# A change to a kernel

A Trainium2 kernel in raw Bass. Each change is traced through the code before it is run; then its result is given, and at the end why.

## The inputs

From the reference program:

~~~python
kernel_name = 'mk_gnn_ffn_d2_gnn_r16_b7a4e7'
~~~

The reference program's inputs, by name, type and shape:

~~~text
x: float32 [6250, 256]
src: int32 [100000]
dst: int32 [100000]
edge_attr_64: float32 [100000, 64]
L0_gnn_W_fc: float32 [256, 256]
L0_gnn_W_e: float32 [64, 256]
L0_gnn_attn_h: float32 [8, 32]
L0_gnn_attn_e: float32 [8, 32]
L0_gnn_attn_t: float32 [8, 32]
L0_gnn_bias: float32 [8, 32]
L0_ffn_sW1: float32 [256, 256]
L0_ffn_sb1: float32 [256]
L0_ffn_sW2: float32 [256, 128]
L0_ffn_sb2: float32 [128]
L0_ffn_sW3: float32 [128, 256]
L0_ffn_sb3: float32 [256]
L0_ffn_eW1: float32 [4, 256, 128]
L0_ffn_eb1: float32 [4, 128]
L0_ffn_eW2: float32 [4, 128, 64]
L0_ffn_eb2: float32 [4, 64]
L0_ffn_eW3: float32 [4, 64, 256]
L0_ffn_eb3: float32 [4, 256]
L0_ffn_gW: float32 [256, 4]
L0_ffn_gb: float32 [4]
L1_gnn_W_src: float32 [256, 256]
L1_gnn_gamma: float32 [256]
L1_gnn_beta: float32 [256]
L1_ffn_router_w: float32 [32, 256]
L1_ffn_router_b: float32 [32]
L1_ffn_W1: float32 [32, 256, 64]
L1_ffn_b1: float32 [32, 64]
L1_ffn_W2: float32 [32, 64, 256]
L1_ffn_b2: float32 [32, 256]
~~~

## The kernel

This version passes the check below. Parts that the changes do not touch are left out, as marked.

~~~python
from contextlib import ExitStack, contextmanager
import concourse.bass as bass
from concourse import mybir
fp32 = mybir.dt.float32
bf16 = mybir.dt.bfloat16
i32 = mybir.dt.int32
u32 = mybir.dt.uint32
ALU = mybir.AluOpType
ACT = mybir.ActivationFunctionType
AX = mybir.AxisListType
P = 125
N, E, D = 6250, 100000, 256
NT = N // P
# ... lines 14 to 18 left out
KD = D // 128
# ... lines 20 to 22 left out
NE, EH = 32, 64
# ... lines 24 to 33 left out
SKIP = 4000000
GT = 2
GC = GT * P
ds = bass.ds
# ... lines 38 to 45 left out
def hold(eng, sem, value, pace):
    eng.wait_ge(sem, value)
    eng.sem_inc(pace, 1)
# ... lines 49 to 74 left out
def program(nc, x, src, dst, edge_attr, W_fc, W_e, attn_h, attn_e, attn_t, bias, sW1, sb1, sW2, sb2, sW3, sb3,
            eW1, eb1, eW2, eb2, eW3, eb3, gW, gb, W_src, gamma, beta, router_w, router_b, W1, b1, W2, b2, out):
    ctx = ExitStack()
# ... lines 78 to 86 left out
    RSUMD = dram("sums_by_rank", (RB * 128 + 1, D))
    XND = dram("normed_rows", (N, D))
    SORTD = dram("rows_by_expert", (TL * 128, PW))
    with ctx:
        def sb(stack, name, shape, dt=fp32):
            return stack.enter_context(nc.sbuf_tensor(name, shape, dt))
        def ps(stack, name, shape, dt=fp32):
            return stack.enter_context(nc.psum_tensor(name, shape, dt))
        current = []
        def sem(name):
            current[-1][1].append(current[-1][0].enter_context(nc.semaphore(name)))
            return current[-1][1][-1]
        def gather_sem(name):
            return ctx.enter_context(nc.semaphore(name))
# ... lines 101 to 107 left out
                    def _(sp):
                        for a, b in runs(sorted(one.num for one in current[-1][1])):
                            sp.sem_clear(range(a, b))
                current.pop()
        def sems(name, n):
            return [sem(f"{name}{k}") for k in range(n)]
        sem.gather = lambda name, n=1: [gather_sem(f"{name}{k}") for k in range(n)]
        pace = {e: ctx.enter_context(nc.semaphore(f"pace_{e}")) for e in ("pe", "act", "dve", "pool", "sp")}
        MEAN = sb(ctx, "MEAN", [P, NT])
        RSTD = sb(ctx, "RSTD", [P, NT])
        ST = sb(ctx, "ST", [P, NT * 6])
        ident = sb(ctx, "ident", [128, 128])
        iota = sb(ctx, "iota", [128, 128])
        below = sb(ctx, "below", [128, 128])
        ones = sb(ctx, "ones", [1, 128])
        epsc = sb(ctx, "epsc", [128, 1])
        RDEG = sb(ctx, "RDEG", [P, NT])
        FIRSTI = sb(ctx, "FIRSTI", [128, NT], i32)
        RANKI = sb(ctx, "RANKI", [128, NT], i32)
# ... lines 127 to 133 left out
        X = GX[0:P, 0:NT * D]
        xm_in, bi_in = sem.gather("xm_in", len(XPARTS)), sem.gather("bias_in")[0]
        with ExitStack() as early:
            a_in = sem.gather("arows", GS)
# ... lines 138 to 140 left out
            with phase():
                constants(nc, sem, ident, iota, below, ones, epsc, FIRSTI, RANKI)
                front(nc, sb, ps, sem, sems, x, src, dst, edge_attr, W_fc, attn_h, attn_t, W_e, attn_e, GX, a_in, ident,
# ... lines 144 to 146 left out
            with phase(), ExitStack() as s:
                ACC = sb(s, "ACC0", [128, KD * NR])
                attend(nc, sb, ps, sem, sems, pace, FT, PRED, CONTU, WHOLE, GX, a_in, ident, iota, SRCT, RELT, GOES, BASEI, ACC,
                       F, ffn_weights(F, sW1, sb1, sW2, sb2, sW3, sb3, eW1, eb1, eW2, eb2, eW3, eb3, gW, gb), GE,
                       (x, X, xm_in, bias, F["BI"], bi_in))
                rank_rows(nc, sb, ps, sem, sems, pace, "a", ident, None, ACC, RSUMD)
            with phase():
                gated_experts(nc, sb, ps, sem, sems, RSUMD, RANKI, XND, F, xm_in, bi_in, X, ST, MEAN, RSTD, ident, ones, epsc,
                              SORTD)
        with phase(), ExitStack() as s:
# ... lines 157 to 174 stand in the diff
    with nc.Block() as block:
        @block.gpsimd
        def _(pool):
            nc.gpsimd.memset(ident[:, :], 0.0).then_inc(set0, 1)
            nc.gpsimd.memset(below[:, :], 1.0).then_inc(set0, 1)
            nc.gpsimd.memset(ones[:, :], 1.0)
            nc.gpsimd.memset(epsc[:, :], EPS)
            nc.gpsimd.memset(FIRSTI[:, :], SKIP)
            nc.gpsimd.memset(RANKI[:, :], RB * 128)
            nc.gpsimd.iota(iota[:, :], pattern=[[1, 128]], base=0, channel_multiplier=0,
                           allow_small_or_imprecise_dtypes=True)
            pool.wait_ge(set0, 2)
            nc.gpsimd.affine_select(out=ident[:, :], in_=ident[:, :], compare_op=ALU.not_equal, fill=1.0,
                                    base=0, pattern=[[-1, 128]], channel_multiplier=1)
            nc.gpsimd.affine_select(out=below[:, :], in_=below[:, :], compare_op=ALU.is_gt, fill=0.0,
                                    base=0, pattern=[[1, 128]], channel_multiplier=-1)
def norm_stats(nc, sb, sem, tag, X, ST, MEAN, RSTD, epsc, rows=False):
    stats_done, sd_done = sem(f"stats_done_{tag}"), sem(f"sd_done_{tag}")
    with ExitStack() as s:
        MV = sb(s, f"MV{tag}", [P, NT, 2])
        SD = sb(s, f"SD{tag}", [P, NT])
        with nc.Block() as block:
            @block.vector
            def _(dve):
# ... lines 199 to 206 left out
                nc.vector.tensor_copy(MEAN[:, :], MV[:, :, 0]).then_inc(stats_done, 1)
# ... lines 208 to 210 left out
            def _(act):
                act.wait_ge(stats_done, 1)
                nc.scalar.activation(SD[:, :], MV[:, :, 1], ACT.Sqrt, bias=epsc[0:P, :]).then_inc(sd_done, 1)
def row_stats(nc, ST, X, i):
    nc.vector.bn_stats(ST[:, ds(i * 6, 6)], X[:, ds(i * D, D)])
def front(nc, sb, ps, sem, sems, x, src, dst, edge_attr, W_fc, attn_h, attn_t, W_e, attn_e, GX, a_in, ident, iota, below,
# ... lines 217 to 221 left out
    NGR = NT // GT
# ... lines 223 to 228 left out
    with ExitStack() as s:
        X = GX[0:P, 0:NT * D]
# ... lines 231 to 233 left out
        MV = sb(s, "MVa", [P, NT, 2])
        SD = sb(s, "SDa", [P, NT])
# ... lines 236 to 253 left out
        XNB = sb(s, "xn", [128, 2 * GT * D])
        XNT = sb(s, "xnT", [128, 2 * GT * KD * P])
        xn = [XNB[0:P, k * GT * D:(k + 1) * GT * D].rearrange("p (m d) -> p m d", d=D) for k in range(2)]
# ... lines 257 to 277 left out
        pT = ps(s, "pT", [128, 512])
# ... lines 279 to 283 left out
        idx_set, ld, q_in, w_in, we_in = sem("idx_set"), sem("dst_in"), sem("src_in"), sem("w_in"), sem("we_in")
# ... lines 285 to 290 left out
        xn_ready, xn_T, xT_ready = sem("xn_ready"), sem("xn_T"), sem("xT_ready")
        f_ready, row_ready, stored = sem("f_ready"), sem("row_ready"), sems("row_stored", 2)
        e_in, e_T, e_copied = sems("attr_in", ER), sems("attr_T", 2), sems("attr_Tcopied", 2)
        sc_ready, v_ready = sem("edge_scores"), sem("edge_scores_kept")
# ... lines 295 to 603 left out
                def norm(g):
                    if g >= 2:
                        dve.wait_ge(xn_T, g - 1)
                    for m in range(GT):
                        i = g * GT + m
                        nc.vector.tensor_scalar(xn[g % 2][:, m, :], X[:, i * D:(i + 1) * D], MEAN[:, i:i + 1],
                                                RSTD[:, i:i + 1], ALU.subtract, ALU.mult).then_inc(xn_ready, 1)
# ... lines 611 to 725 left out
    RW = D + H0
# ... lines 727 to 734 left out
        SC = sb(s, "SCT", [EP, H0, UT])
# ... lines 736 to 763 left out
        pL = ps(s, "apL", [128, 512])
# ... lines 765 to 771 left out
        e_ready, u_ready, v_ready, x_ready = sem("scores_T"), sem("scores_U"), sem("scores_less_max"), sem("scores_exp")
# ... lines 773 to 1038 left out
                    nc.vector.tensor_tensor(R["sb"][:, :], ends_of(GQ), XA[:, 1, :], ALU.mult)
# ... lines 1040 to 1121 left out
    K = 8
# ... lines 1123 to 1145 left out
            def _(pool):
                for t in range(ES):
                    g, m = divmod(t, K)
                    if m == 0 and g >= R:
                        pool.wait_ge(prod[last_bank(g)], g // R * 2 + g % R // 2)
                    pool.indirect_dma_start(G[g % R][m][:, :], None, TABLE[:, :],
                                            bass.IndirectOffsetOnAxis(ap=SRCT[:, t:t + 1], axis=0)
                                            ).then_inc(g_in[g % R][m], 16)
# ... lines 1154 to 1205 left out
    K = 7
# ... lines 1207 to 1209 left out
        pT = [ps(s, f"pRT{tag}{k}", [128, 512]) for k in range(K)]
        W = sb(s, f"RWT{tag}", [128, KD, D])
        w_in = sem(f"rank_w_in_{tag}")
        c_ready, t_ready, r_ready, r_out = (sems(f"col_ready_{tag}", K), sems(f"rank_T_{tag}", K),
                                            sems(f"rrow_ready_{tag}", K), sems(f"rrow_out_{tag}", K))
# ... lines 1215 to 1242 left out
            def _(dve):
                for k in range(K):
                    dve.sem_inc(r_ready[k], 1)
                with dve.Fori(0, RB // K) as g:
                    for k in range(K):
                        hold(dve, t_ready[k], g + 2, pace["dve"])
                        hold(dve, r_out[k], g * 16 + 16, pace["dve"])
                        nc.vector.tensor_copy(row[k][:, :], pT[k][:, 0:D]).then_inc(r_ready[k], 1)
# ... lines 1251 to 1289 left out
def gated_experts(nc, sb, ps, sem, sems, RSUMD, RANKI, XND, F, x_in, bi_in, X, ST, MEAN, RSTD, ident, ones, epsc, SORTD):
# ... lines 1291 to 1296 left out
    with ExitStack() as s:
        S1, S2, S3, E1, E2, E3, OB3, GW, GBB, B1, B2, C1, C2, SEL, PADT, BI = (F[n] for n in (
            "S1", "S2", "S3", "E1", "E2", "E3", "OB3", "GW", "GBB", "B1", "B2", "C1", "C2", "SEL", "PADT", "BI"))
        Y = [sb(s, f"Y{k}", [128, YC * D]) for k in range(2)]
        MV = [sb(s, f"MVm{k}", [P, NT, 2]) for k in range(2)]
        SD = [sb(s, f"SDm{k}", [P, NT]) for k in range(2)]
        NROW = [sb(s, f"nrow{k}", [P, XC * D]) for k in range(2)]
        y_in, y_free = sem.gather("y_in", 2), sem("y_free")
# ... lines 1305 to 1307 left out
        xn = [sb(s, f"fxn{k}", [P, D]) for k in range(GT)]
        xT = [sb(s, f"fxT{k}", [128, KD, GC]) for k in range(2)]
# ... lines 1310 to 1316 left out
        r_ = {n: sb(s, f"gred_{n}", [P, GT]) for n in ("mx", "sum", "v1", "v2", "d", "e", "f", "t")}
        pT = ps(s, "fpT", [128, 512])
# ... lines 1319 to 1322 left out
        xn_ready, t_ready, x_ready = sem("fxn_ready"), sem("fxT_psum"), sem("fxT_ready")
        l_ready, w_ready, wt_ready, wt_copied, wb_ready, ex_ready, gx_ready = (
            sem("glogits"), sem("gweights"), sem("gwT"), sem("gwT_copied"), sem("gw_spread"), sem("gexp"), sem("gexp_in"))
        e2_ready, e2w_ready, o_ready, x_done = sem("e2_ready"), sem("e2w_ready"), sems("fout", GT), sem("x_updated")
        o_read, l_read = sems("fout_read", GT), sem("glogits_read")
# ... lines 1328 to 1330 left out
        bank = [n % 3 for n in range(NM)]
        per = [bank.count(b) for b in range(3)]
        def gather(pool, q):
            if q >= 2:
                pool.wait_ge(y_free, q - 1)
            for m in range(YC):
                i = q * YC + m
                pool.indirect_dma_start(Y[q % 2][:, m * D:(m + 1) * D], None, RSUMD[:, :],
                                        bass.IndirectOffsetOnAxis(ap=RANKI[:, i:i + 1], axis=0)
                                        ).then_inc(y_in[q % 2], 16)
        NGR = NT // GT
        with nc.Block() as block:
# ... lines 1343 to 1355 left out
            def _(pool):
                for q in range(NY):
                    gather(pool, q)
# ... lines 1359 to 1414 left out
                def normed(g):
                    for m in range(GT):
                        i = g * GT + m
                        nc.vector.tensor_scalar(xn[m][:, :], X[:, ds(i * D, D)], MEAN[:, ds(i, 1)],
                                                RSTD[:, ds(i, 1)], ALU.subtract, ALU.mult).then_inc(xn_ready, 1)
# ... lines 1420 to 1424 left out
                    nc.vector.tensor_reduce(r_["mx"][:, :], g_["l"][:, :, :], AX.X, ALU.max)
# ... lines 1426 to 1500 left out
                def normed(g, k):
                    act.wait_ge(t_ready, g + 1)
                    nc.scalar.activation(xT[k][:, :, :].rearrange("p c (k q) -> p k c q", q=P),
                                         pT[:, 0:GT * KD * P].rearrange("p (k c q) -> p k c q", c=KD, q=P),
                                         ACT.Copy).then_inc(x_ready, 1)
# ... lines 1506 to 1554 left out
            def _(pe):
# ... lines 1556 to 1561 left out
                def turn(g):
                    pe.wait_ge(xn_ready, g * GT + GT)
                    for m in range(GT):
                        for c in range(KD):
                            last = nc.tensor.transpose(pT[:, (m * KD + c) * P:(m * KD + c + 1) * P],
                                                       xn[m][:, c * 128:(c + 1) * 128], ident[0:P, 0:P])
                    last.then_inc(t_ready, 1)
# ... lines 1569 to 1585 left out
                def rest(g, k, more):
                    def mid(n, pairs):
# ... lines 1588 to 1590 left out
                        last.then_inc(m_ready[bank[n]], 1)
# ... lines 1592 to 1610 left out
                    pe.wait_ge(m_read[bank[KD + NG]], g * per[bank[KD + NG]] + (KD + NG) // 3 + 2)
                    for m in range(GT):
                        pe.wait_ge(o_read[m], g + 1)
                        o = pO[m][0:P, 0:D]
                        a = slice(m * P, (m + 1) * P)
                        nc.tensor.matmul(o, h2[:, a], S3[:, :], start=True, stop=False)
                        nc.tensor.matmul(o, wT[k][:, a], OB3[:, :], start=False, stop=False)
                    pe.wait_ge(e2w_ready, g + 1)
                    for m in range(GT):
                        a = slice(m * P, (m + 1) * P)
                        for b in range(NB):
# ... lines 1622 to 1787 stand in the diff
        FIRST = sb(s, "FIRSTM", [P, NE * NT])
        xn = [sb(s, f"rxn{k}", [P, GT, D]) for k in range(2)]
# ... lines 1790 to 1796 stand in the diff
        CTL = sb(s, "CTL", [P, NE])
        OFFS = sb(s, "OFFS", [P, NE])
        UNE = sb(s, "UNE", [P, NE])
# ... lines 1800 to 1832 stand in the diff
                    pool.indirect_dma_start(SORTD[:, :], bass.IndirectOffsetOnAxis(ap=POSI[:, i:i + 1], axis=0),
# ... lines 1834 to 1839 stand in the diff
                    nc.scalar.activation(PAY[0:P, g * GT:(g + 1) * GT, 0:D],
# ... lines 1841 to 1938 stand in the diff
                nc.vector.tensor_scalar(TLS[:, :], TLS[:, :], 0.5 - 1.0 / 256, None, ALU.subtract)
                dve.drain()
                nc.vector.tensor_scalar(TLS[:, :], TLS[:, :], 12582912.0, None, ALU.add)
                dve.drain()
                nc.vector.tensor_scalar(TLS[:, :], TLS[:, :], 12582912.0, None, ALU.subtract)
                dve.drain()
                nc.vector.tensor_tensor_scan(CTL[:, :], UNE[:, :], TLS[:, :], 0.0, ALU.mult, ALU.add)
                dve.drain()
                nc.vector.tensor_tensor(OFFS[:, :], CTL[:, :], TLS[:, :], ALU.subtract)
                dve.drain()
                nc.vector.tensor_scalar(OFFS[:, :], OFFS[:, :], 128.0, 1.0, ALU.mult, ALU.subtract)
# ... lines 1950 to 1958 left out
                dve.wait_ge(id_set, 6)
                nc.vector.tensor_copy(POSI[0:P, :], POSF[:, :]).then_inc(pos_ready, 1)
# ... lines 1961 to 1975 left out
def expert_tiles(nc, sb, ps, sem, sems, SORTD, put, TE1, TE2, M1, b1, M2, ident, out):
    S = 4
# ... lines 1978 to 1983 left out
        xn = [sb(s, f"sxn{k}", [128, D]) for k in range(S)]
        xT = [sb(s, f"sxT{k}", [128, KD * 128]) for k in range(2)]
# ... lines 1986 to 1988 left out
        pT = [ps(s, f"spT{k}", [128, 512]) for k in range(2)]
# ... lines 1990 to 1995 left out
        xn_ready, t_ready, x_ready = sem("sxn_ready"), sem("sxT_psum"), sem("sxT_ready")
# ... lines 1997 to 2000 left out
            def _(sp):
                sp.dma_start(B1B[:, :], b1.rearrange("e h -> (e h)").partition_broadcast(128)).then_inc(b_in, 16)
                sp.wait_ge(put, 16 * NT)
                for j in range(TL):
                    if j >= TS:
                        sp.wait_ge(o_ready, j - TS + 1)
                    sp.dma_start(T[j % TS][:, :], SORTD[j * 128:(j + 1) * 128, :]).then_inc(t_in[j % TS], 16)
                sp.wait_ge(b_in, 16)
            @block.gpsimd
            def _(pool):
                for j in range(TL):
                    pool.wait_ge(o_ready, j + 1)
                    pool.indirect_dma_start(out[:, :], bass.IndirectOffsetOnAxis(ap=ID[j % S][:, :], axis=0),
                                            O[j % S][:, :], None, bounds_check=N - 1, oob_is_err=False).then_inc(out_done[j % S], 16)
                for k in range(S):
                    pool.wait_ge(out_done[k], 16 * ((TL - k + S - 1) // S))
# ... lines 2017 to 2087 left out
                def norm(j):
                    dve.wait_ge(t_in[j % TS], 16 * (j // TS + 1))
                    if j >= S:
                        dve.wait_ge(t_ready, j - S + 1)
                    v = T[j % TS]
                    nc.vector.tensor_scalar(xn[j % S][:, :], v[:, 0:D], v[:, D:D + 1], v[:, D + 1:D + 2],
                                            ALU.subtract, ALU.mult).then_inc(xn_ready, 1)
# ... lines 2095 to 2137 left out
~~~

## The check

Each version is built for the chip and then run in the instruction-level simulator with its race detector on. The run must end, and the outputs must be finite and agree with the reference within bounds. A version can fail by a data race, a semaphore race, a deadlock, NaN or inf, wrong values, a read of memory that it has not written, or a refusal by the build. The simulator fills memory that was never written with NaN and refuses most reads of bytes that still belong to an earlier tile.

## Change 1, to the kernel above

~~~diff
--- before.py
+++ after.py
@@ -157,18 +157,16 @@
             ACC = sb(s, "ACC1", [128, KD * NR])
             sum_segments(nc, sb, ps, sem, sems, pace, "b", XND, iota, SRCT, RELT, BASEI, ACC)
             rank_rows(nc, sb, ps, sem, sems, pace, "b", ident, W_src, ACC, RSUMD)
-        M1 = sb(ctx, "M1", [128, KD, NE * EH])
-        M2 = sb(ctx, "M2", [EH + 1, NE, D])
-        with phase():
-            mean_layer(nc, sb, ps, sem, sems, pace, RSUMD, RANKI, RDEG, gamma, beta, W1, W2, b2, M1, M2, X, ST, MEAN, RSTD,
-                       ident, epsc)
         PAY = sb(ctx, "PAY", [128, NT, PW])
         POSI = sb(ctx, "POSI", [128, NT], i32)
         TE1 = sb(ctx, "TE1", [1, TL], i32)
         TE2 = sb(ctx, "TE2", [1, TL], i32)
+        Z = sb(ctx, "Z", [128, KD * N])
+        M1 = Z[:, 0:KD * NE * EH].rearrange("p (k n) -> p k n", k=KD)
+        M2 = Z[0:EH + 1, KD * NE * EH:KD * NE * EH + NE * D].rearrange("h (e d) -> h e d", d=D)
         with phase():
-            norm_stats(nc, sb, sem, "d", X, ST, MEAN, RSTD, epsc)
-            put = route_tokens(nc, sb, ps, sem, sems, router_w, router_b, X, MEAN, RSTD, ident, iota, below, ones, PAY, POSI, TE1, TE2, SORTD)
+            put = mean_route(nc, sb, ps, sem, sems, RSUMD, RANKI, RDEG, gamma, beta, W1, W2, b2, Z, M1, M2, X, ST, MEAN, RSTD,
+                             ident, iota, below, epsc, router_w, router_b, PAY, POSI, TE1, TE2, SORTD)
             expert_tiles(nc, sb, ps, sem, sems, SORTD, put, TE1, TE2, M1, b1, M2, ident, out)
 def constants(nc, sem, ident, iota, below, ones, epsc, FIRSTI, RANKI):
     set0 = sem("const_set")
@@ -1622,166 +1620,134 @@
                             last = nc.tensor.matmul(pO[m][0:P, 0:D], e2w[:, b, a], E3[:, b, :], start=False, stop=(b == NB - 1))
                         last.then_inc(o_ready[m], 1)
                 unrolled(NGR, 2, lambda c, k, i: first(c, k), lambda c, k, i, more: rest(c, k, more))
-def mean_layer(nc, sb, ps, sem, sems, pace, RSUMD, RANKI, RDEG, gamma, beta, W1, W2, b2, M1, M2, X, ST, MEAN,
-               RSTD, ident, epsc):
+def mean_route(nc, sb, ps, sem, sems, RSUMD, RANKI, RDEG, gamma, beta, W1, W2, b2, Z, M1, M2, X, ST, MEAN, RSTD, ident, iota,
+               below, epsc, router_w, router_b, PAY, POSI, TE1, TE2, SORTD):
     K = 5
+    NGR = NT // GT
+    CH = 5
+    ZC = Z[:, :].rearrange("p (c n) -> p c n", c=KD)
     with ExitStack() as s:
         GA = sb(s, "GA", [128, KD])
         BE = sb(s, "BE", [128, KD])
-        Z = sb(s, "Z", [128, KD, N])
-        BST = sb(s, "BST", [128, KD, NT, 6])
         BMV = sb(s, "BMV", [128, KD, 2])
-        NMR = sb(s, "NMR", [P, NT])
-        nmr = sem("mean_over_sd")
         SC = sb(s, "SC", [128, KD])
         SH = sb(s, "SH", [128, KD])
-        Y = [sb(s, f"mY{k}", [128, K * D]) for k in range(2)]
-        xn = [sb(s, f"mxn{k}", [P, D]) for k in range(K)]
-        z = [sb(s, f"mz{k}", [P, D]) for k in range(K)]
-        zr = [sb(s, f"zr{k}", [128, KD, P]) for k in range(K)]
-        pT = [ps(s, f"mpT{k}", [128, 512]) for k in range(K)]
-        w_in, y_in, y_free = sem("bn_w_in"), sem.gather("my_in", 2), sems("my_free", 2)
-        x_ready, z_ready, t_ready, b_read = (sems("mxn_ready", K), sems("mz_ready", K), sems("mz_T", K),
-                                             sems("mz_copied", K))
-        with nc.Block() as block:
-            @block.sync
-            def _(sp):
-                sp.dma_start(GA[:, :], gamma.rearrange("(k p) -> p k", p=128), allow_slow_non_contiguous=True).then_inc(w_in, 16)
-                sp.dma_start(BE[:, :], beta.rearrange("(k p) -> p k", p=128), allow_slow_non_contiguous=True).then_inc(w_in, 16)
-                n = 32
-                for k in range(KD):
-                    for q in range(4):
-                        a = slice(q * NE // 4, (q + 1) * NE // 4)
-                        sp.dma_start(M1[:, k, :].rearrange("p (e h) -> p e h", h=EH)[:, a, :],
-                                     W1[a, k * 128:(k + 1) * 128, :].rearrange("e p h -> p e h")).then_inc(w_in, 16)
-                        n += 16
-                sp.dma_start(M2[0:EH, :, :], W2.rearrange("e h d -> h e d")).then_inc(w_in, 16)
-                sp.dma_start(M2[EH:EH + 1, :, :], b2.rearrange("(o e) d -> o e d", o=1)).then_inc(w_in, 16)
-                sp.wait_ge(w_in, n + 32)
-            @block.gpsimd
-            def _(pool):
-                for q in range(NT // K):
-                    if q >= 2:
-                        pool.wait_ge(y_free[q % 2], q // 2)
-                    for m in range(K):
-                        i = q * K + m
-                        pool.indirect_dma_start(Y[q % 2][:, m * D:(m + 1) * D], None, RSUMD[:, :],
-                                                bass.IndirectOffsetOnAxis(ap=RANKI[:, i:i + 1], axis=0)
-                                                ).then_inc(y_in[q % 2], 16)
-            @block.vector
-            def _(dve):
-                nc.vector.scalar_tensor_tensor(NMR[:, :], MEAN[:, :], -1.0, RSTD[:, :], ALU.mult, ALU.mult).then_inc(nmr, 1)
-                def columns(q):
-                    for m in range(K):
-                        dve.wait_ge(b_read[m], q + 2)
-                        for c in range(KD):
-                            i = q * K + m
-                            nc.vector.bn_stats(BST[:, c, i, :], Z[:, c, i * P:(i + 1) * P])
-                for q in range(NT // K):
-                    dve.wait_ge(y_in[q % 2], 16 * K * (q // 2 + 1))
-                    for m in range(K):
-                        i = q * K + m
-                        dve.wait_ge(x_ready[m], q + 1)
-                        last = nc.vector.scalar_tensor_tensor(z[m][:, :], Y[q % 2][0:P, m * D:(m + 1) * D], RDEG[:, i:i + 1],
-                                                              xn[m][:, :], ALU.mult, ALU.add)
-                        last.then_inc(z_ready[m], 1)
-                    dve.wait_ge(z_ready[K - 1], q + 1)
-                    dve.sem_inc(y_free[q % 2], 1)
-                    if q:
-                        columns(q - 1)
-                columns(NT // K - 1)
-            @block.scalar
-            def _(act):
-                act.wait_ge(nmr, 1)
-                def normed(q):
-                    for m in range(K):
-                        i = q * K + m
-                        if q:
-                            act.wait_ge(z_ready[m], q)
-                        nc.scalar.activation(xn[m][:, :], X[:, i * D:(i + 1) * D], ACT.Identity, bias=NMR[:, i:i + 1],
-                                             scale=RSTD[:, i:i + 1]).then_inc(x_ready[m], 1)
-                normed(0)
-                for q in range(NT // K):
-                    for m in range(K):
-                        i = q * K + m
-                        act.wait_ge(t_ready[m], q + 1)
-                        nc.scalar.activation(Z[:, :, i * P:(i + 1) * P], pT[m][:, 0:2 * P].rearrange("p (c q) -> p c q", c=KD),
-                                             ACT.Copy).then_inc(b_read[m], 1)
-                    if q + 1 < NT // K:
-                        normed(q + 1)
-            @block.tensor
-            def _(pe):
-                for m in range(K):
-                    pe.sem_inc(b_read[m], 1)
-                for g in range(NT // K):
-                    for m in range(K):
-                        pe.wait_ge(z_ready[m], g + 1)
-                        pe.wait_ge(b_read[m], g + 1)
-                        for c in range(KD):
-                            last = nc.tensor.transpose(pT[m][:, c * P:(c + 1) * P], z[m][:, c * 128:(c + 1) * 128],
-                                                       ident[0:P, 0:P])
-                        last.then_inc(t_ready[m], 1)
-        agg, sq = sem("bn_agg"), sem("bn_sqrt")
-        with nc.Block() as block:
-            @block.vector
-            def _(dve):
-                for c in range(KD):
-                    nc.vector.bn_aggr(BMV[:, c, :], BST[:, c, :, :].rearrange("p g f -> p (g f)"))
-                dve.drain()
-                nc.vector.tensor_copy(SH[:, :], BMV[:, :, 1]).then_inc(agg, 1)
-                dve.wait_ge(sq, 1)
-                nc.vector.reciprocal(SC[:, :], SC[:, :])
-                dve.drain()
-                nc.vector.tensor_tensor(SC[:, :], SC[:, :], GA[:, :], ALU.mult)
-                dve.drain()
-                nc.vector.tensor_tensor(SH[:, :], BMV[:, :, 0], SC[:, :], ALU.mult)
-                dve.drain()
-                nc.vector.tensor_tensor(SH[:, :], BE[:, :], SH[:, :], ALU.subtract)
-            @block.scalar
-            def _(act):
-                act.wait_ge(agg, 1)
-                nc.scalar.activation(SC[:, :], SH[:, :], ACT.Sqrt, bias=epsc[:, :]).then_inc(sq, 1)
-        zr_ready, zt_ready, zx_done = sems("zr_ready", K), sems("zT_psum", K), sems("z_added", K)
-        with nc.Block() as block:
-            @block.scalar
-            def _(act):
-                for m in range(K):
-                    act.sem_inc(zt_ready[m], 1)
-                with act.Fori(0, NT // K) as g:
-                    for m in range(K):
-                        hold(act, zt_ready[m], g + 1, pace["act"])
-                        for c in range(KD):
-                            last = nc.scalar.activation(zr[m][:, c, :], Z[:, c, ds((g * K + m) * P, P)], ACT.Relu,
-                                                        bias=SH[:, c:c + 1], scale=SC[:, c:c + 1])
-                        last.then_inc(zr_ready[m], 1)
-            @block.tensor
-            def _(pe):
-                for m in range(K):
-                    pe.sem_inc(zx_done[m], 1)
-                with pe.Fori(0, NT // K) as g:
-                    for m in range(K):
-                        hold(pe, zr_ready[m], g + 1, pace["pe"])
-                        hold(pe, zx_done[m], g + 1, pace["pe"])
-                        nc.tensor.matmul(pT[m][:, D:D + 128], ident[:, :], ident[:, :], start=True, stop=True)
-                        for c in range(KD):
-                            last = nc.tensor.transpose(pT[m][0:P, c * 128:(c + 1) * 128], zr[m][:, c, :], ident[:, :])
-                        last.then_inc(zt_ready[m], 1)
-            @block.vector
-            def _(dve):
-                with dve.Fori(0, NT // K) as g:
-                    for m in range(K):
-                        hold(dve, zt_ready[m], g + 2, pace["dve"])
-                        v = X[:, ds((g * K + m) * D, D)]
-                        nc.vector.tensor_tensor(v, v, pT[m][0:P, 0:D], ALU.add).then_inc(zx_done[m], 1)
-                    dve.drain()
-                    for m in range(K):
-                        row_stats(nc, ST, X, g * K + m)
-def route_tokens(nc, sb, ps, sem, sems, router_w, router_b, X, MEAN, RSTD, ident, iota, below, ones, PAY, POSI, TE1, TE2, SORTD):
-    NGR = NT // GT
-    with ExitStack() as s:
         RWN = sb(s, "RWN", [NE, D])
         RW = sb(s, "RW", [128, KD, NE])
         RBB = sb(s, "RBB", [P, NE])
+        MV = sb(s, "MVd", [P, NT, 2])
+        SD = sb(s, "SDd", [P, NT])
+        bank = [ps(s, f"mpT{k}", [128, 512]) for k in range(K)]
+        pL = [ps(s, f"rpL{k}", [128, 512]) for k in range(2)]
+        pC = ps(s, "rpC", [128, 512])
+        pT, pZ, pX = bank, bank[0:2], bank[2:4]
+        nmr, w_in, rw_in, m_in = sem("mean_over_sd"), sem("bn_w_in"), sem("rw_in"), sem("expert_w_in")
+        y_in, y_free = sem.gather("my_in", 2), sems("my_free", 2)
+        x_ready, z_ready, t_ready, b_read = (sems("mxn_ready", K), sems("mz_ready", K), sems("mz_T", K),
+                                             sems("mz_copied", K))
+        agg, sq, scaled = sem("bn_agg"), sem("bn_sqrt"), sem("bn_scaled")
+        rt, rw_ready = sem("router_T"), sem("router_Tcopied")
+        with ExitStack() as one:
+            BST = sb(one, "BST", [128, KD, NT, 6])
+            NMR = sb(one, "NMR", [P, NT])
+            Y = [sb(one, f"mY{k}", [128, K * D]) for k in range(2)]
+            xn = [sb(one, f"mxn{k}", [P, D]) for k in range(K)]
+            z = [sb(one, f"mz{k}", [P, D]) for k in range(K)]
+            with nc.Block() as block:
+                @block.sync
+                def _(sp):
+                    sp.dma_start(GA[:, :], gamma.rearrange("(k p) -> p k", p=128), allow_slow_non_contiguous=True).then_inc(w_in, 16)
+                    sp.dma_start(BE[:, :], beta.rearrange("(k p) -> p k", p=128), allow_slow_non_contiguous=True).then_inc(w_in, 16)
+                    sp.dma_start(RWN[:, :], router_w[:, :]).then_inc(rw_in, 16)
+                    sp.dma_start(RBB[:, :], router_b.partition_broadcast(P)).then_inc(rw_in, 16)
+                    sp.wait_ge(w_in, 32)
+                    sp.wait_ge(rw_in, 32)
+                @block.gpsimd
+                def _(pool):
+                    for q in range(NT // K):
+                        if q >= 2:
+                            pool.wait_ge(y_free[q % 2], q // 2)
+                        for m in range(K):
+                            i = q * K + m
+                            pool.indirect_dma_start(Y[q % 2][:, m * D:(m + 1) * D], None, RSUMD[:, :],
+                                                    bass.IndirectOffsetOnAxis(ap=RANKI[:, i:i + 1], axis=0)
+                                                    ).then_inc(y_in[q % 2], 16)
+                @block.vector
+                def _(dve):
+                    nc.vector.scalar_tensor_tensor(NMR[:, :], MEAN[:, :], -1.0, RSTD[:, :], ALU.mult, ALU.mult).then_inc(nmr, 1)
+                    def columns(q):
+                        for m in range(K):
+                            dve.wait_ge(b_read[m], q + 2)
+                            for c in range(KD):
+                                i = q * K + m
+                                nc.vector.bn_stats(BST[:, c, i, :], ZC[:, c, i * P:(i + 1) * P])
+                    for q in range(NT // K):
+                        dve.wait_ge(y_in[q % 2], 16 * K * (q // 2 + 1))
+                        for m in range(K):
+                            i = q * K + m
+                            dve.wait_ge(x_ready[m], q + 1)
+                            nc.vector.scalar_tensor_tensor(z[m][:, :], Y[q % 2][0:P, m * D:(m + 1) * D], RDEG[:, i:i + 1],
+                                                           xn[m][:, :], ALU.mult, ALU.add).then_inc(z_ready[m], 1)
+                        dve.wait_ge(z_ready[K - 1], q + 1)
+                        dve.sem_inc(y_free[q % 2], 1)
+                        if q:
+                            columns(q - 1)
+                        if q == 1:
+                            dve.wait_ge(rt, 1)
+                            nc.vector.tensor_copy(RW[:, :, :], pL[0][:, 0:KD * NE].rearrange("p (c e) -> p c e", e=NE)
+                                                  ).then_inc(rw_ready, 1)
+                    columns(NT // K - 1)
+                    dve.drain()
+                    for c in range(KD):
+                        nc.vector.bn_aggr(BMV[:, c, :], BST[:, c, :, :].rearrange("p g f -> p (g f)"))
+                    dve.drain()
+                    nc.vector.tensor_copy(SH[:, :], BMV[:, :, 1]).then_inc(agg, 1)
+                    dve.wait_ge(w_in, 32)
+                    dve.wait_ge(sq, 1)
+                    nc.vector.reciprocal(SC[:, :], SC[:, :])
+                    dve.drain()
+                    nc.vector.tensor_tensor(SC[:, :], SC[:, :], GA[:, :], ALU.mult)
+                    dve.drain()
+                    nc.vector.tensor_tensor(SH[:, :], BMV[:, :, 0], SC[:, :], ALU.mult)
+                    dve.drain()
+                    nc.vector.tensor_tensor(SH[:, :], BE[:, :], SH[:, :], ALU.subtract).then_inc(scaled, 1)
+                @block.scalar
+                def _(act):
+                    act.wait_ge(nmr, 1)
+                    def normed(q):
+                        for m in range(K):
+                            i = q * K + m
+                            if q:
+                                act.wait_ge(z_ready[m], q)
+                            nc.scalar.activation(xn[m][:, :], X[:, i * D:(i + 1) * D], ACT.Identity, bias=NMR[:, i:i + 1],
+                                                 scale=RSTD[:, i:i + 1]).then_inc(x_ready[m], 1)
+                    normed(0)
+                    for q in range(NT // K):
+                        for m in range(K):
+                            i = q * K + m
+                            act.wait_ge(t_ready[m], q + 1)
+                            nc.scalar.activation(ZC[:, :, i * P:(i + 1) * P], pT[m][:, 0:2 * P].rearrange("p (c q) -> p c q", c=KD),
+                                                 ACT.Copy).then_inc(b_read[m], 1)
+                        if q + 1 < NT // K:
+                            normed(q + 1)
+                    act.wait_ge(agg, 1)
+                    nc.scalar.activation(SC[:, :], SH[:, :], ACT.Sqrt, bias=epsc[:, :]).then_inc(sq, 1)
+                @block.tensor
+                def _(pe):
+                    for m in range(K):
+                        pe.sem_inc(b_read[m], 1)
+                    pe.wait_ge(rw_in, 32)
+                    for c in range(KD):
+                        last = nc.tensor.transpose(pL[0][:, c * NE:(c + 1) * NE], RWN[:, c * 128:(c + 1) * 128], ident[0:NE, 0:NE])
+                    last.then_inc(rt, 1)
+                    for g in range(NT // K):
+                        for m in range(K):
+                            pe.wait_ge(z_ready[m], g + 1)
+                            pe.wait_ge(b_read[m], g + 1)
+                            for c in range(KD):
+                                last = nc.tensor.transpose(pT[m][:, c * P:(c + 1) * P], z[m][:, c * 128:(c + 1) * 128],
+                                                           ident[0:P, 0:P])
+                            last.then_inc(t_ready[m], 1)
         ONEM = sb(s, "ONEM", [P, P])
         IDF = sb(s, "IDF", [P, NT])
         IDEC = sb(s, "IDEC", [P, NE])
@@ -1790,7 +1756,9 @@
         xT = [sb(s, f"rxT{k}", [128, KD, GC]) for k in range(2)]
         LG = sb(s, "LGA", [P, NT, NE])
         HOTE = sb(s, "HOTE", [P, NE, NT])
-        CUM = sb(s, "CUM", [P, NE, NT])
+        ZR = sb(s, "ZR", [128, NE * NT])
+        CUM = ZR[0:P, :].rearrange("p (e i) -> p e i", i=NT)
+        zr = [ZR[:, k * KD * GC:(k + 1) * KD * GC].rearrange("p (c q) -> p c q", c=KD) for k in range(2)]
         MX = sb(s, "MXA", [P, NT])
         CNT = sb(s, "CNTE", [P, NE])
         TLS = sb(s, "TLS", [P, NE])
@@ -1800,33 +1768,38 @@
         POSF = sb(s, "POSF", [P, NT])
         TEF = sb(s, "TEF", [1, TL])
         TEG = sb(s, "TEG", [1, TL])
-        pT = [ps(s, f"rpT{k}", [128, 512]) for k in range(2)]
-        pL = [ps(s, f"rpL{k}", [128, 512]) for k in range(2)]
-        pC = ps(s, "rpC", [128, 512])
-        put, pads, pos_ready = sem.gather("tokens_sorted")[0], sem("pads_set"), sem("positions")
-        w_in, rt, rw_ready, id_set = sem("rw_in"), sem("router_T"), sem("router_Tcopied"), sem("ids_set")
-        xn_ready, t_ready, x_ready, l_ready, l_read = (sem("rxn_ready"), sem("rxT_psum"), sem("rxT_ready"),
-                                                       sem("rlogits"), sem("rlogits_read"))
+        put, pads, pos_ready, id_set = sem.gather("tokens_sorted")[0], sem("pads_set"), sem("positions"), sem("ids_set")
+        zr_ready, zt_ready, z_added, v_ready, sd_ready = (sem("zr_ready"), sem("zT_psum"), sem("z_added"), sem("var_ready"),
+                                                          sem("sd_ready"))
+        xn_ready, xt_psum, xt_ready, l_ready, l_read = (sem("rxn_ready"), sem("rxT_psum"), sem("rxT_ready"),
+                                                        sem("rlogits"), sem("rlogits_read"))
         cnt_ready, pre_ready, pay_ready = sem("expert_counts"), sem("expert_prefix"), sem("payload_rows")
         with nc.Block() as block:
             @block.sync
             def _(sp):
-                sp.dma_start(RWN[:, :], router_w[:, :]).then_inc(w_in, 16)
-                sp.dma_start(RBB[:, :], router_b.partition_broadcast(P)).then_inc(w_in, 16)
-                sp.wait_ge(w_in, 32)
+                sp.wait_ge(zr_ready, NGR)
+                n = 0
+                for k in range(KD):
+                    for q in range(4):
+                        a = slice(q * NE // 4, (q + 1) * NE // 4)
+                        sp.dma_start(M1[:, k, :].rearrange("p (e h) -> p e h", h=EH)[:, a, :],
+                                     W1[a, k * 128:(k + 1) * 128, :].rearrange("e p h -> p e h")).then_inc(m_in, 16)
+                        n += 16
+                sp.dma_start(M2[0:EH, :, :], W2.rearrange("e h d -> h e d")).then_inc(m_in, 16)
+                sp.dma_start(M2[EH:EH + 1, :, :], b2.rearrange("(o e) d -> o e d", o=1)).then_inc(m_in, 16)
+                sp.wait_ge(m_in, n + 32)
             @block.gpsimd
             def _(pool):
+                nc.gpsimd.iota(IDEC[:, :], pattern=[[-1, NE]], base=NE, channel_multiplier=0,
+                               allow_small_or_imprecise_dtypes=True).then_inc(id_set, 1)
+                nc.gpsimd.memset(PAY[96:128, :, :], 0.0).then_inc(pads, 1)
                 nc.gpsimd.memset(ONEM[:, :], 1.0).then_inc(id_set, 1)
                 nc.gpsimd.memset(FIRST[:, :], 1.0).then_inc(id_set, 1)
                 nc.gpsimd.iota(IDF[:, :], pattern=[[1, NT]], base=0, channel_multiplier=NT,
                                allow_small_or_imprecise_dtypes=True).then_inc(id_set, 1)
-                nc.gpsimd.iota(IDEC[:, :], pattern=[[-1, NE]], base=NE, channel_multiplier=0,
-                               allow_small_or_imprecise_dtypes=True).then_inc(id_set, 1)
-                pool.wait_ge(id_set, 4)
+                nc.gpsimd.memset(POSI[:, :], SKIP).then_inc(id_set, 1)
+                pool.wait_ge(id_set, 5)
                 nc.gpsimd.memset(FIRST[:, :].rearrange("p (e i) -> p e i", i=NT)[:, :, 0], 0.0).then_inc(id_set, 1)
-                nc.gpsimd.memset(POSI[:, :], SKIP).then_inc(id_set, 1)
-                pool.wait_ge(id_set, 6)
-                nc.gpsimd.memset(PAY[96:128, :, :], 0.0).then_inc(pads, 1)
                 pool.wait_ge(pos_ready, 1)
                 pool.wait_ge(pay_ready, NGR + 1)
                 for i in range(NT):
@@ -1834,6 +1807,22 @@
                                             PAY[:, i, :], None, bounds_check=TL * 128 - 1, oob_is_err=False).then_inc(put, 16)
             @block.scalar
             def _(act):
+                def relu(g):
+                    k = g % 2
+                    if g >= 2:
+                        act.wait_ge(zt_ready, g - 1)
+                    for c in range(KD):
+                        last = nc.scalar.activation(zr[k][:, c, :], ZC[:, c, g * GC:(g + 1) * GC], ACT.Relu,
+                                                    bias=SH[:, c:c + 1], scale=SC[:, c:c + 1])
+                    last.then_inc(zr_ready, 1)
+                def copy(g):
+                    k = g % 2
+                    act.wait_ge(xt_psum, g + 1)
+                    if g >= 2:
+                        act.wait_ge(l_ready, g - 1)
+                    nc.scalar.activation(xT[k][:, :, :].rearrange("p c (k q) -> p k c q", q=P),
+                                         pX[k][:, 0:GT * KD * P].rearrange("p (k c q) -> p k c q", c=KD, q=P),
+                                         ACT.Copy).then_inc(xt_ready, 1)
                 def payload(g):
                     if g == 0:
                         act.wait_ge(pads, 1)
@@ -1841,98 +1830,131 @@
                                          X[:, g * GT * D:(g + 1) * GT * D].rearrange("p (m d) -> p m d", d=D),
                                          ACT.Copy).then_inc(pay_ready, 1)
                 late = 8
+                relu(0)
+                relu(1)
                 for g in range(NGR):
-                    k = g % 2
-                    act.wait_ge(t_ready, g + 1)
-                    if g >= 2:
-                        act.wait_ge(l_ready, g - 1)
-                    nc.scalar.activation(xT[k][:, :, :].rearrange("p c (k q) -> p k c q", q=P),
-                                         pT[k][:, 0:GT * KD * P].rearrange("p (k c q) -> p k c q", c=KD, q=P),
-                                         ACT.Copy).then_inc(x_ready, 1)
+                    act.wait_ge(v_ready, g + 1)
+                    nc.scalar.activation(SD[:, g * GT:(g + 1) * GT], MV[:, g * GT:(g + 1) * GT, 1], ACT.Sqrt,
+                                         bias=epsc[0:P, :]).then_inc(sd_ready, 1)
+                    if g:
+                        copy(g - 1)
+                    if g + 2 < NGR:
+                        relu(g + 2)
                     if g >= late:
                         payload(g - late)
+                copy(NGR - 1)
                 for g in range(NGR - late, NGR):
                     payload(g)
-                nc.scalar.activation(PAY[0:P, :, D], MEAN[:, :], ACT.Copy)
+                act.wait_ge(xn_ready, NGR)
+                act.wait_ge(id_set, 5)
+                nc.scalar.activation(PAY[0:P, :, D], MV[:, :, 0], ACT.Copy)
                 nc.scalar.activation(PAY[0:P, :, D + 1], RSTD[:, :], ACT.Copy)
                 nc.scalar.activation(PAY[0:P, :, PW - 1], IDF[:, :], ACT.Copy).then_inc(pay_ready, 1)
             @block.tensor
             def _(pe):
-                pe.wait_ge(w_in, 32)
-                for c in range(KD):
-                    last = nc.tensor.transpose(pT[0][:, c * NE:(c + 1) * NE], RWN[:, c * 128:(c + 1) * 128], ident[0:NE, 0:NE])
-                last.then_inc(rt, 1)
-                pe.wait_ge(rw_ready, 1)
+                def turnz(g):
+                    k = g % 2
+                    pe.wait_ge(zr_ready, g + 1)
+                    if g >= 2:
+                        pe.wait_ge(z_added, g - 1)
+                    for m in range(GT):
+                        for c in range(KD):
+                            last = nc.tensor.transpose(pZ[k][0:P, m * D + c * 128:m * D + (c + 1) * 128],
+                                                       zr[k][:, c, m * P:(m + 1) * P], ident[:, :])
+                    last.then_inc(zt_ready, 1)
                 def turn(g):
                     k = g % 2
-                    pe.wait_ge(xn_ready, (g + 1) * GT)
+                    pe.wait_ge(xn_ready, g + 1)
                     if g >= 2:
-                        pe.wait_ge(x_ready, g - 1)
+                        pe.wait_ge(xt_ready, g - 1)
                     for m in range(GT):
                         for c in range(KD):
-                            last = nc.tensor.transpose(pT[k][:, (m * KD + c) * P:(m * KD + c + 1) * P],
+                            last = nc.tensor.transpose(pX[k][:, (m * KD + c) * P:(m * KD + c + 1) * P],
                                                        xn[k][:, m, c * 128:(c + 1) * 128], ident[0:P, 0:P])
-                    last.then_inc(t_ready, 1)
-                turn(0)
-                for g in range(NGR):
+                    last.then_inc(xt_psum, 1)
+                def logits(g):
                     k = g % 2
-                    if g + 1 < NGR:
-                        turn(g + 1)
-                    pe.wait_ge(x_ready, g + 1)
+                    pe.wait_ge(xt_ready, g + 1)
                     if g >= 2:
                         pe.wait_ge(l_read, g - 1)
-                    nc.tensor.matmul(pL[k][:, 256:512], ident[:, :], xT[k][:, :, :].rearrange("p c q -> p (c q)")[:, 0:256],
-                                     start=True, stop=True)
                     for m in range(GT):
                         o = pL[k][0:P, m * NE:(m + 1) * NE]
                         for c in range(KD):
                             last = nc.tensor.matmul(o, xT[k][:, c, m * P:(m + 1) * P], RW[:, c, :], start=(c == 0),
                                                     stop=(c == KD - 1))
                     last.then_inc(l_ready, 1)
+                pe.wait_ge(rw_ready, 1)
+                turnz(0)
+                for g in range(NGR + 2):
+                    if g >= 2:
+                        logits(g - 2)
+                    if g + 1 < NGR:
+                        turnz(g + 1)
+                    if 1 <= g <= NGR:
+                        turn(g - 1)
                 pe.wait_ge(cnt_ready, 1)
-                pe.wait_ge(id_set, 1)
+                pe.wait_ge(id_set, 5)
                 nc.tensor.matmul(pC[0:P, 0:NE], below[0:P, 0:P], CNT[:, :], start=True, stop=True)
                 nc.tensor.matmul(pC[0:P, NE:2 * NE], ONEM[:, :], CNT[:, :], start=True, stop=True).then_inc(pre_ready, 1)
             @block.vector
             def _(dve):
-                dve.wait_ge(w_in, 32)
-                dve.wait_ge(rt, 1)
-                nc.vector.tensor_copy(RW[:, :, :], pT[0][:, 0:KD * NE].rearrange("p (c e) -> p c e", e=NE)).then_inc(rw_ready, 1)
-                def norm(g):
-                    k = g % 2
-                    if g >= 2:
-                        dve.wait_ge(t_ready, g - 1)
-                    for m in range(GT):
-                        i = g * GT + m
-                        nc.vector.tensor_scalar(xn[k][:, m, :], X[:, i * D:(i + 1) * D], MEAN[:, i:i + 1],
-                                                RSTD[:, i:i + 1], ALU.subtract, ALU.mult).then_inc(xn_ready, 1)
-                norm(0)
-                for g in range(NGR):
-                    if g + 1 < NGR:
-                        norm(g + 1)
+                nc.vector.memset(UNE[:, :], 1.0)
+                def choose(q):
+                    o = slice(q * CH * GT, (q + 1) * CH * GT)
+                    v, mx = LG[:, o, :], MX[:, o]
+                    best = mx.unsqueeze(2).to_broadcast([P, CH * GT, NE])
+                    dve.drain()
+                    nc.vector.tensor_reduce(mx, v, AX.X, ALU.max)
+                    dve.drain()
+                    nc.vector.tensor_tensor(v, v, best, ALU.is_equal)
+                    dve.drain()
+                    if q == 0:
+                        dve.wait_ge(id_set, 1)
+                    nc.vector.tensor_tensor(v, v, IDEC[:, :].unsqueeze(1).to_broadcast([P, CH * GT, NE]), ALU.mult)
+                    dve.drain()
+                    nc.vector.tensor_reduce(mx, v, AX.X, ALU.max)
+                    dve.drain()
+                    nc.vector.tensor_tensor(HOTE[:, :, o].rearrange("p e i -> p i e"), v, best, ALU.is_equal)
+                def logits_in(g):
                     dve.wait_ge(l_ready, g + 1)
                     nc.vector.tensor_tensor(LG[:, g * GT:(g + 1) * GT, :],
                                             pL[g % 2][0:P, 0:GT * NE].rearrange("p (k e) -> p k e", e=NE),
                                             RBB[:, :].unsqueeze(1).to_broadcast([P, GT, NE]), ALU.add).then_inc(l_read, 1)
-                dve.drain()
-                def over_experts(v):
-                    return v[:, :].unsqueeze(2).to_broadcast([P, NT, NE])
-                nc.vector.tensor_reduce(MX[:, :], LG[:, :, :], AX.X, ALU.max)
-                dve.drain()
-                nc.vector.tensor_tensor(LG[:, :, :], LG[:, :, :], over_experts(MX), ALU.is_equal)
-                dve.drain()
-                dve.wait_ge(id_set, 5)
-                nc.vector.tensor_tensor(LG[:, :, :], LG[:, :, :], IDEC[:, :].unsqueeze(1).to_broadcast([P, NT, NE]), ALU.mult)
-                dve.drain()
-                nc.vector.tensor_reduce(MX[:, :], LG[:, :, :], AX.X, ALU.max)
-                dve.drain()
-                nc.vector.tensor_tensor(HOTE[:, :, :].rearrange("p e i -> p i e"), LG[:, :, :], over_experts(MX), ALU.is_equal)
-                dve.drain()
+                for g in range(NGR + 2):
+                    if g < NGR:
+                        dve.wait_ge(zt_ready, g + 1)
+                        v = X[:, g * GT * D:(g + 1) * GT * D]
+                        nc.vector.tensor_tensor(v, v, pZ[g % 2][0:P, 0:GT * D], ALU.add).then_inc(z_added, 1)
+                        dve.drain()
+                        for i in range(g * GT, (g + 1) * GT):
+                            row_stats(nc, ST, X, i)
+                    if g >= 2:
+                        logits_in(g - 2)
+                    if g < NGR:
+                        dve.drain()
+                        for i in range(g * GT, (g + 1) * GT):
+                            last = nc.vector.bn_aggr(MV[:, i, :], ST[:, i * 6:i * 6 + 6])
+                        last.then_inc(v_ready, 1)
+                    if 1 <= g <= NGR:
+                        k = (g - 1) % 2
+                        dve.wait_ge(sd_ready, g)
+                        nc.vector.reciprocal(RSTD[:, (g - 1) * GT:g * GT], SD[:, (g - 1) * GT:g * GT])
+                        dve.drain()
+                        if g >= 3:
+                            dve.wait_ge(xt_psum, g - 2)
+                        for m in range(GT):
+                            i = (g - 1) * GT + m
+                            last = nc.vector.tensor_scalar(xn[k][:, m, :], X[:, i * D:(i + 1) * D], MV[:, i, 0:1],
+                                                           RSTD[:, i:i + 1], ALU.subtract, ALU.mult)
+                        last.then_inc(xn_ready, 1)
+                    if g >= 2 and (g - 1) % CH == 0:
+                        choose((g - 1) // CH - 1)
+                dve.drain()
+                dve.wait_ge(id_set, 6)
                 nc.vector.tensor_tensor_scan(CUM[:, :, :].rearrange("p e i -> p (e i)"), FIRST[:, :],
                                              HOTE[:, :, :].rearrange("p e i -> p (e i)"), 0.0, ALU.mult, ALU.add)
                 dve.drain()
                 nc.vector.tensor_copy(CNT[:, :], CUM[:, :, NT - 1]).then_inc(cnt_ready, 1)
-                nc.vector.memset(UNE[:, :], 1.0)
                 dve.wait_ge(pre_ready, 1)
                 nc.vector.tensor_scalar(TLS[:, :], pC[0:P, NE:2 * NE], 127.0, 1.0 / 128, ALU.add, ALU.mult)
                 dve.drain()
~~~

### Trace

1. The diff, in order.
- Hunk 1: `Z` [128, KD*N] moves to `ctx`. `M1` and `M2` become views of `Z`. One phase now runs `mean_route` and `expert_tiles`.
- Hunk 2: `mean_layer` and `route_tokens` merge. The first block also loads `RWN` and `RBB` (`rw_in`), transposes into `pL[0]`, and computes `SC` and `SH`. There are 5+2+1 PSUM tensors, with `pZ = bank[0:2]` and `pX = bank[2:4]`.
- Hunk 3: `CUM` and `zr[0..1]` become views of `ZR` [128, 1600].
- Hunk 4: new semaphores. The W1, W2 and b2 loads go behind `zr_ready`, and the GpSimd set-up is reordered.
- Hunks 5 and 6: ScalarE gains `relu`, `copy` and a Sqrt per group. TensorE gains `turnz` and `logits`. VectorE gains the residual add, the statistics and `choose`.

2. Sizes: NT=50, KD=2, NGR=25, GC=250. `M1` takes columns 0..4095 of `Z`, and `M2` takes 4096..12287 of 12500, so both fit. `zr[1]` ends at column 1000 of 1600. PSUM uses 8 banks of 8, all inside stack `s`, which closes before `expert_tiles`. SBUF grows: `Z` (50000 B) replaces `M1` plus `M2` (49152 B) here, and `MV`, `SD` and the BN vectors add under 1 KiB. In the first block `PAY` is now live, but the large routing buffers come after `one` is freed. `PW` and the size of `GX` are left out, so no total can be formed.

3. First block. Are `RW` and `SC` ordered? TensorE waits `rw_in` 32, transposes into `pL[0]` and increments `rt`. VectorE waits `rt` 1 at q=1 before it copies. `dve.wait_ge(w_in, 32)` covers both DMAs before `GA` and `BE` are read. `columns(9)` waits `b_read[m]` 11, which is 1 preset plus 10 copies. `dve.drain()` then separates `bn_stats` from `bn_aggr`. The Sqrt reads `SH` after `agg`, and VectorE rewrites `SH` only after `sq`.

4. The semaphore `scaled` is incremented but has no printed wait. `relu(0)` reads `SH` and `SC` in the next block. The passing code hands `SH` and `SC` across a block edge with no semaphore and meets the race detector, so the block end is a barrier. That barrier also covers the buffers that reuse the memory of `one`.

5. Can the loads into `M1` and `M2` overtake reads of `ZC`? `sp.wait_ge(zr_ready, NGR)` needs all 25 `relu` calls, each of which increments on its last activation. The Trainium skill, "PSUM — Partial Sum Buffer", states that the ScalarE queue is strict FIFO and that engine-attached increments fire on completion. Only ScalarE increments `zr_ready`. The final `sp.wait_ge(m_in, n + 32)` needs 160, which is all ten DMAs, before `expert_tiles` starts.

6. `zr` and `pZ` slots.
- `relu(2)` waits `zt_ready` 1, so `turnz(0)` has read `zr[0]`. `relu(24)` waits 23.
- `turnz(g)` waits `zr_ready` g+1 and `z_added` g-1, so the add has drained `pZ[k]`.
- Output columns run up to `D + 256` = 512, one bank, on partitions 0..124. The input is [128, 125] with a 128-wide `ident`.
- The `CUM` scan follows `zt_ready` 25, which VectorE waits for at g=24. All `relu` writes and `turnz` reads of `ZR` are therefore finished.

7. `xn`, `pX`, `xT` and `pL`.
- Group j=g-1 writes `xn[k]` after `xt_psum` g-2 = j-1, the turn of group j-2.
- `turn(j)` waits `xn_ready` j+1, now one increment per group, and `xt_ready` j-1.
- `copy(j)` waits `xt_psum` j+1 and `l_ready` j-1.
- `logits(j)` waits `xt_ready` j+1 and `l_read` j-1.
- In `pL[k]`, group m=0 closes before m=1 starts. The second `start` clears bits only, so columns 0..31 keep their data. The removed dummy matmul wrote columns 256..511, which `logits_in` does not read.

8. Is there a deadlock? Writing A for ScalarE, T for TensorE and V for VectorE:
- A: relu0, relu1. T: turnz0, turnz1. V0: add0, `v_ready` 1. A0: sqrt0, relu2.
- V1: add1, `v_ready` 2, norm0. T1: turnz2 (needs `z_added` 1), turn0. A1: sqrt1, copy0, relu3.
- T2: logits0, turnz3, turn1. V2: add2, `logits_in(0)`, norm1.
- Middle trips repeat this pattern.
- End: V25 does `logits_in(23)` and norm24. T25 does logits23 and turn24. A does `copy(24)`. T26 does logits24, and V26 does `logits_in(24)`.
No cycle appears. `choose` runs at g = 6, 11, 16, 21, 26 for q = 0..4. At g=6, `logits_in(0..4)` have filled rows 0..9, and at g=26 rows up to 49 are filled.

9. Same-engine hazards on VectorE. Drains stand between the add and `row_stats`, between `row_stats` and `bn_aggr`, and between `reciprocal` and `tensor_scalar`. `MV[:, i, 0:1]` was written a trip earlier, and the `sd_ready` wait follows it. `choose` opens with a drain. `UNE` is set at the start, many drains before its scan.

10. `payload(g)` reads `X`, which VectorE now updates in the same block. `payload(g - 8)` follows `act.wait_ge(v_ready, g + 1)`, and `bn_aggr` follows the drained add. The tail calls follow `v_ready` 25. The copies of `MV` and `RSTD` follow `xn_ready` 25. `pads` is waited for in `payload(0)`. `pay_ready` totals 25+1, which matches `NGR + 1`.

11. `id_set`. The increments come from `IDEC`, `ONEM`, `FIRST`, `IDF` and `POSI`, then `pool.wait_ge(id_set, 5)`, then the sixth.
- A wait for 5 means exactly the first five, because the sixth sits behind that wait. This covers `IDF` for ScalarE and `ONEM` for TensorE.
- A wait for 6 covers `FIRST` and `POSI`.
- Can `dve.wait_ge(id_set, 1)` in `choose(0)` be met by an increment other than that of `IDEC`? All increments come from one engine, and `IDEC` is issued first. The Trainium skill, "TensorE: Matmul & The Clock Gate", states that GpSimd is strict FIFO per Q7 core. "GPSIMD Engine Reference" states that completion needs all eight cores. It warns that cores can run ahead into the next instruction, but a later instruction cannot complete until each core has finished its share of the `IDEC` iota. The first increment therefore implies `IDEC` is written.

12. Values. The variance comes from `MV[:, :, 1]` plus `epsc`, followed by Sqrt and reciprocal, per group of two tiles. The payload's mean now comes from `MV[:, :, 0]`, all written by `v_ready` 25. `MEAN` is read only for `NMR`. The old `RSTD` is read only in the first block. `ZC` has the layout of the old `Z`.

13. Weighing. No fault follows from the printed lines. The riskiest new access is the DMA of W1 and W2 over `Z`, which `sp.wait_ge(zr_ready, NGR)` closes. Next come the wait for `id_set` 1, closed by GpSimd's order, and the SBUF total, which could not be formed. The forecast is a pass.

Verdict before the run: it passes the check (chance of passing: 77 in 100).

### Result

The version failed with a data race.

~~~text
RaceCondition: Serialization hazard (Pool instruction with Q7 core 6 writing SBUF partitions 96-111 then Pool instruction with Q7 core 0 writing SBUF partitions 96-111): the earlier instruction is Pool instruction #1753 and engine Pool is only synchronized with Pool instructions through #1752 when the current instruction issues; two Q7 cores both reading, or both writing, the same 16 SBUF partitions at the same time can corrupt data and hang the Pool engine (seen on trn2 hardware). Make the Pool engine wait for the earlier instruction's completion before it issues the current one.
Earlier instruction:
I-49783 :  PL Iota out=[dt.float32@IDEC_set:[[32, 125], [1, 32]]] pattern=[[-1, 32]] base=32 channel_multiplier=0  update:S[ids_set]++1
Current instruction:
I-49784 :  PL Memset out=[dt.float32@PAY_set+1243200:[[12950, 32], [1, 12950]]] mode=Const constant=0  update:S[pads_set]++1
~~~

## Trying a fix

The message pairs the iota into `IDEC`, instruction #1753, with the memset of `PAY[96:128, :, :]`. Pool is synchronized only through #1752. Q7 cores count from an operand's start partition: the iota starts at 0, so core 6 writes partitions 96-111, while the memset starts at 96, so core 0 writes them. Different tensors do not help. The old order put this memset after `pool.wait_ge(id_set, 6)`; hunk 4 moved it between set-up instructions without a wait. The same slip follows it: `ONEM` starts at 0, so its core 6 can meet the memset's core 0. A repair must wait for `id_set` 1 before the memset and `pads` 1 after it, or put an explicit drain in place of either wait. Moving the memset back would also serve, but would lose the early pads. The other printed set-up instructions start at 0.

~~~diff
--- before.py
+++ after.py
@@ -1793,5 +1793,7 @@
                 nc.gpsimd.iota(IDEC[:, :], pattern=[[-1, NE]], base=NE, channel_multiplier=0,
                                allow_small_or_imprecise_dtypes=True).then_inc(id_set, 1)
+                pool.wait_ge(id_set, 1)
                 nc.gpsimd.memset(PAY[96:128, :, :], 0.0).then_inc(pads, 1)
+                pool.wait_ge(pads, 1)
                 nc.gpsimd.memset(ONEM[:, :], 1.0).then_inc(id_set, 1)
                 nc.gpsimd.memset(FIRST[:, :], 1.0).then_inc(id_set, 1)
~~~

Both sides of the memset are now separated by completions, so neither neighbour shares partitions 96-111 with it in flight. No count changes: `id_set` still reaches 5, then 6, and `pads` 1. Each new wait depends only on an earlier Pool instruction, so no cycle arises. The later `id_set` increments stay ordered after the one that `choose(0)` counts. What remains is a second fault hidden by the first, in the long VectorE schedule or in left-out lines. Chance of passing: 86 in 100.

The patched version passed the check.

The run confirms that the order with both waits passes the check; the patched version was not run on a chip. The patch cures the fault and keeps the early `PAY` memset. It gives up the overlap of that memset with the `IDEC` iota and the `ONEM` memset. Neither wait was tested alone. "Moving the memset back would also serve" was not run either, and the old order also had `pool.wait_ge(id_set, 6)` before it. The word "must" in the try holds only for a memset kept between the `IDEC` iota and the `ONEM` memset, where an explicit drain would do in place of either wait.

## Why change 1 failed

Two Q7 cores must not both write, or both read, the same 16 partitions at once, even in different tensors. That rule comes from the message. The Trainium skill, "GPSIMD Engine Reference", adds that a core may start the next instruction before the others finish. Before the change, completion waits stood on both sides of the memset: `id_set` 6 before it and `pay_ready` after it, which ScalarE first raises behind `act.wait_ge(pads, 1)`. The message reports the corruption and hangs as seen on trn2 hardware.

The trace in hindsight. Step 11 visited the GpSimd block but tested only what the `id_set` waits imply. It cited the warning "that cores can run ahead into the next instruction" and applied it to `dve.wait_ge(id_set, 1)` alone. It never looked at the iota's neighbour on the same engine. Step 1 reduced the edit to "the GpSimd set-up is reordered", and step 10 checked `pads` only for ScalarE's `payload(0)`.

The unchecked assumption was that consecutive GpSimd writes to different tensors need no wait. The diff showed `pool.wait_ge(id_set, 6)` removed from directly before the `PAY` memset, the one instruction of this set-up that starts away from partition 0. Step 13's "No fault follows from the printed lines" is false.

To carry over. When GpSimd instructions are reordered, list the waits that left with each moved line. Check that an instruction starting at another partition, such as `PAY[96:128, :, :]`, is separated by a completion wait or an explicit drain from each GpSimd instruction, before or after it, in which another core writes partitions that it writes or reads partitions that it reads, even in a different tensor.
